# A change to a kernel

A Trainium2 kernel in Tile for eight cores. Each change is traced through the code before it is run; then its result is given, and at the end why.

## The reference

~~~python
import numpy as np
import jax
import jax.numpy as jnp
def _softmax(x, axis=-1):
    return jax.nn.softmax(x, axis=axis)
def _gelu(x):
    return jax.nn.gelu(x, approximate=True)
def _silu(x):
    return jax.nn.silu(x)
def _sigmoid(x):
    return jax.nn.sigmoid(x)
def _layernorm(x, axis=-1, eps=1e-5):
    m = jnp.mean(x, axis=axis, keepdims=True)
    v = jnp.var(x, axis=axis, keepdims=True)
    return (x - m) / jnp.sqrt(v + eps)
def _scatter_add(tgt, idx, src, axis=0):
    return tgt.at[idx].add(src)
def _segment_sum(src, seg, n):
    return jax.ops.segment_sum(src, seg, n)
kernel_name = 'mk_conv_preact_d2_conv_nchw128_485cb5'
def setup_float32(seed: int = 0):
    np.random.seed(seed)
    _w = jnp.asarray
    def _rec_inputs():
        import jax
        import jax.numpy as jnp
        _gk = jax.random.key(0)
        x = -0.000125 + 0.9999 * jax.random.normal(jax.random.fold_in(_gk, 1), (16, 128, 128, 128), jnp.float32)
        return x
    x = _rec_inputs()
    def _L0_conv_setup():
        import jax, jax.numpy as jnp
        import numpy as np
        B, DIM, H, W = (16, 128, 128, 128)
        HID = 2 * DIM
        K = 3
        def _conv1x1(x, w, b):
            return jnp.einsum('bchw,oc->bohw', x, w) + b[None, :, None, None]
        key = jax.random.key(0)
        ks = jax.random.split(key, 10)
        s = 0.05
        return {'x': jax.random.normal(ks[0], (B, DIM, H, W), dtype=jnp.float32), 'w_in': jax.random.normal(ks[1], (HID, DIM), dtype=jnp.float32) * s, 'b_in': jax.random.normal(ks[2], (HID,), dtype=jnp.float32) * s, 'kg_w1': jax.random.normal(ks[3], (HID, HID), dtype=jnp.float32) * s, 'kg_b1': jax.random.normal(ks[4], (HID,), dtype=jnp.float32) * s, 'kg_w2': jax.random.normal(ks[5], (HID * K * K, HID), dtype=jnp.float32) * s, 'kg_b2': jax.random.normal(ks[6], (HID * K * K,), dtype=jnp.float32) * s, 'w_out': jax.random.normal(ks[7], (DIM, HID), dtype=jnp.float32) * s, 'b_out': jax.random.normal(ks[8], (DIM,), dtype=jnp.float32) * s}
    _L0_conv_all = _L0_conv_setup()
    _L0_conv_in = {k: v for k, v in _L0_conv_all.items() if k in ('w_in', 'b_in', 'kg_w1', 'kg_b1', 'kg_w2', 'kg_b2', 'w_out', 'b_out', )}
    del _L0_conv_all
    def _L1_conv_setup():
        import jax, jax.numpy as jnp
        import numpy as np
        B, C, H, W = (4, 128, 256, 256)
        key = jax.random.key(0)
        k = jax.random.split(key, 6)
        x = jax.random.normal(k[0], (B, C, H, W), dtype=jnp.float32)
        freq_mask = jax.random.uniform(k[1], (1, C, 1, 1), dtype=jnp.float32)
        amp_w = jax.random.normal(k[2], (C, C), dtype=jnp.float32) * 0.05
        amp_b = jax.random.normal(k[3], (C,), dtype=jnp.float32) * 0.05
        phase_w = jax.random.normal(k[4], (C, C), dtype=jnp.float32) * 0.05
        phase_b = jax.random.normal(k[5], (C,), dtype=jnp.float32) * 0.05
        return {'x': x, 'freq_mask': freq_mask, 'amp_w': amp_w, 'amp_b': amp_b, 'phase_w': phase_w, 'phase_b': phase_b}
    _L1_conv_all = _L1_conv_setup()
    _L1_conv_in = {k: v for k, v in _L1_conv_all.items() if k in ('freq_mask', 'amp_w', 'amp_b', 'phase_w', 'phase_b', )}
    del _L1_conv_all
    return {
        "x": x,
        "L0_conv_w_in": _L0_conv_in["w_in"],
        "L0_conv_b_in": _L0_conv_in["b_in"],
        "L0_conv_kg_w1": _L0_conv_in["kg_w1"],
        "L0_conv_kg_b1": _L0_conv_in["kg_b1"],
        "L0_conv_kg_w2": _L0_conv_in["kg_w2"],
        "L0_conv_kg_b2": _L0_conv_in["kg_b2"],
        "L0_conv_w_out": _L0_conv_in["w_out"],
        "L0_conv_b_out": _L0_conv_in["b_out"],
        "L1_conv_freq_mask": _L1_conv_in["freq_mask"],
        "L1_conv_amp_w": _L1_conv_in["amp_w"],
        "L1_conv_amp_b": _L1_conv_in["amp_b"],
        "L1_conv_phase_w": _L1_conv_in["phase_w"],
        "L1_conv_phase_b": _L1_conv_in["phase_b"],
    }
def reference_float32(x, L0_conv_w_in, L0_conv_b_in, L0_conv_kg_w1, L0_conv_kg_b1, L0_conv_kg_w2, L0_conv_kg_b2, L0_conv_w_out, L0_conv_b_out, L1_conv_freq_mask, L1_conv_amp_w, L1_conv_amp_b, L1_conv_phase_w, L1_conv_phase_b):
    import jax
    import jax.numpy as jnp
    def _L0_conv_ref(x, w_in, b_in, kg_w1, kg_b1, kg_w2, kg_b2, w_out, b_out):
        import jax, jax.numpy as jnp
        import numpy as np
        B, DIM, H, W = (16, 128, 128, 128)
        HID = 2 * DIM
        K = 3
        def _conv1x1(x, w, b):
            return jnp.einsum('bchw,oc->bohw', x, w) + b[None, :, None, None]
        b, _, h, w = x.shape
        xh = _conv1x1(x, w_in, b_in)
        c = xh.shape[1]
        pooled = jnp.mean(xh, axis=(2, 3))
        hcx = jax.nn.relu(pooled @ kg_w1.T + kg_b1)
        kernels = (hcx @ kg_w2.T + kg_b2).reshape(b, c, K, K)
        x_r = xh.reshape(1, b * c, h, w)
        k_r = kernels.reshape(b * c, 1, K, K)
        y = jax.lax.conv_general_dilated(x_r, k_r, window_strides=(1, 1), padding=((1, 1), (1, 1)), feature_group_count=b * c, dimension_numbers=('NCHW', 'OIHW', 'NCHW'))
        y = y.reshape(b, c, h, w)
        y = y * jnp.tanh(jax.nn.softplus(y))
        return _conv1x1(y, w_out, b_out)
    def _L1_conv_ref(x, freq_mask, amp_w, amp_b, phase_w, phase_b):
        import jax, jax.numpy as jnp
        import numpy as np
        B, C, H, W = (4, 128, 256, 256)
        xf = jnp.fft.fftshift(jnp.fft.fft(x, axis=1), axes=1) * freq_mask
        amp = jnp.einsum('bchw,oc->bohw', xf.real, amp_w) + amp_b[None, :, None, None]
        ph = jnp.einsum('bchw,oc->bohw', xf.imag, phase_w) + phase_b[None, :, None, None]
        xc = jax.lax.complex(amp, ph)
        xi = jnp.fft.ifft(jnp.fft.ifftshift(xc, axes=1), axis=1)
        return jax.nn.relu(jnp.real(xi))
    def _gn(v, G=32, eps=1e-5):
        B_, C_, H_, W_ = v.shape
        g = v.reshape(B_, G, C_ // G, H_, W_)
        m = jnp.mean(g, axis=(2, 3, 4), keepdims=True)
        s = jnp.var(g, axis=(2, 3, 4), keepdims=True)
        return ((g - m) / jnp.sqrt(s + eps)).reshape(v.shape)
    def _ln_c(v, eps=1e-6):
        m = jnp.mean(v, axis=1, keepdims=True)
        s = jnp.var(v, axis=1, keepdims=True)
        return (v - m) / jnp.sqrt(s + eps)
    def _ln_t(v, eps=1e-5):
        m = jnp.mean(v, axis=-1, keepdims=True)
        s = jnp.var(v, axis=-1, keepdims=True)
        return (v - m) / jnp.sqrt(s + eps)
    def _to_tokens(v):
        B_, C_, H_, W_ = v.shape
        return v.reshape(B_, C_, H_ * W_).transpose(0, 2, 1)
    def _from_tokens(t, like):
        B_, C_, H_, W_ = like.shape
        return t.transpose(0, 2, 1).reshape(B_, C_, H_, W_)
    x = x + _L0_conv_ref(_gn(x), L0_conv_w_in, L0_conv_b_in, L0_conv_kg_w1, L0_conv_kg_b1, L0_conv_kg_w2, L0_conv_kg_b2, L0_conv_w_out, L0_conv_b_out)
    x = x + _L1_conv_ref(_gn(x), L1_conv_freq_mask, L1_conv_amp_w, L1_conv_amp_b, L1_conv_phase_w, L1_conv_phase_b)
    return x
_drawn_inputs = setup_float32
def setup_float32(seed=0):
    import zlib
    import numpy as np
    out = dict(_drawn_inputs(seed))
    spreads = {}
    factors = {'L0_conv_b_in': 3.519,
     'L0_conv_kg_w1': 3.404,
     'L0_conv_kg_b1': 2.901,
     'L1_conv_amp_b': 26.813,
     'L1_conv_phase_b': 24.029}
    for name, (base, spread) in spreads.items():
        noise = np.random.default_rng([zlib.crc32(name.encode()), seed]).standard_normal(out[name].shape)
        drawn = base * np.exp(spread * noise) if base else spread * noise
        out[name] = jnp.asarray(drawn.astype(out[name].dtype))
    for name, factor in factors.items():
        out[name] = (out[name] * factor).astype(out[name].dtype)
    return out
def setup_inputs():
    return {k: jnp.asarray(v).astype(jnp.bfloat16) for k, v in setup_float32(0).items()}
def reference(**inputs):
    out = reference_float32(**{k: v.astype(jnp.float32) for k, v in inputs.items()})
    return jax.tree.map(lambda v: v.astype(jnp.bfloat16), out)
~~~

## The kernel

This version passes the check below. Parts that the changes do not touch are left out, as marked.

~~~python
import numpy as np
from concourse import mybir, bass
from concourse.libnrt import PhysicalAddress, get_dma_mask_from_physical
from concourse.replica_groups import logical_to_physical_core_id
BF = mybir.dt.bfloat16
F32 = mybir.dt.float32
AF = mybir.ActivationFunctionType
ALU = mybir.AluOpType
AX = mybir.AxisListType
ET = mybir.EngineType
NI, C, HID, NT = 16, 128, 256, 9
RPC, W = 16, 128
PX = RPC * W
NB, NU = 2, 12
GN_EPS = 1e-5
ALL8 = [list(range(8))]
BATCHES = [(0, 2), (2, 5), (5, 10), (10, 16)]
RING = 10
def input_shard_spec():
    return {}
def _constants():
    k = np.arange(128)
# ... lines 23 to 36 left out
                def val(h, w):
                    hh, ww = 16 * r + h + dy - 1, w + dx - 1
                    return 0.0 if (0 <= hh < 128 and 0 <= ww < 128) else -1.0
# ... lines 40 to 46 left out
def kernel(tc, ins, outs):
# ... lines 48 to 56 left out
    with ExitStack() as es:
        P = lambda name, bufs, **kw: es.enter_context(tc.tile_pool(name=name, bufs=bufs, **kw))
        cp = P("const", 1)
        wk = P("work", 2)
# ... lines 61 to 65 left out
        def small(shape, dt, name, tag=None, bufs=None):
            kw = {} if bufs is None else {"bufs": bufs}
            return sm.tile(shape, dt, name=name, tag=tag or name, **kw)
        def psmall(name):
            return ps.tile([128, 512], F32, name=name, tag="ps")
        E_TOP, E_BOT = ((pid + 7) % 8) * RPC + RPC - 1, ((pid + 1) % 8) * RPC
        xt = {}
        def load_x(i, eng, halo=True):
            xt[i] = cp.tile([128, 18, W], BF, name=f"x{i}", tag="xr", bufs=RING)
            eng.dma_start(out=xt[i][:, 1:17, :], in_=x[i, :, bass.ds(pid * RPC, RPC), :])
            if halo:
                load_halo(i, eng)
        def load_halo(i, eng):
            eng.dma_start(out=xt[i][:, 0, :], in_=x[i, :, bass.ds(E_TOP, 1), :].rearrange("c h w -> c (h w)"))
            eng.dma_start(out=xt[i][:, 17, :], in_=x[i, :, bass.ds(E_BOT, 1), :].rearrange("c h w -> c (h w)"))
        def where(i):
            for bi, (a, b) in enumerate(BATCHES):
                if a <= i < b:
                    return bi, i - a
        lst = [small([128, b - a, 3], F32, f"lst{a}", tag=f"lst{a}", bufs=1) for a, b in BATCHES]
        def xflat(i):
            return xt[i][:, 1:17, :].rearrange("p h w -> p (h w)")
        def stat_sum(i):
            bi, j = where(i)
            junk = wk.tile([128, PX], BF, name=f"jk{i}", tag="e")[:] if i < 2 else xflat(i)
            nc.vector.tensor_scalar(out=junk, in0=xflat(i), scalar1=1.0, scalar2=0.0, op0=ALU.mult, op1=ALU.add, accum_out=lst[bi][:, j, 0:1])
        def stat_sq(i, k, dve=False):
            bi, j = where(i)
            v = xflat(i)[:, k * 1024:(k + 1) * 1024]
            acc_ = lst[bi][:, j, 1 + k:2 + k]
            if dve:
                junk = wk.tile([128, PX], BF, name=f"jk{i}_{k}", tag="e")
                nc.vector.scalar_tensor_tensor(out=junk[:, 0:1024], in0=v, scalar=1.0, in1=v, op0=ALU.mult, op1=ALU.mult, accum_out=acc_)
            else:
                junk = wk.tile([128, 1024], BF, name=f"ja{i}_{k}", tag="jq", bufs=1)
                nc.scalar.activation(out=junk[:], in_=v, func=AF.Square, accum_out=acc_)
        batch_ev = {}
        def batch_exchange(bi):
            a, b = BATCHES[bi]
            n = b - a
            every = small([128, 8, n, 3], F32, f"ev_b{bi}", tag="ev", bufs=1)
            with tc.collective(replica_groups=ALL8, shared_outs=[every[:]], sems=1) as cc:
                cc.remote_dma_broadcast_einops(every[:].rearrange("p r n k -> p r (n k)"), lst[bi][:].rearrange("p n k -> p (n k)"), remote_sem=cc.sems[0], repeat="R p f -> S p R f")
                cc.wait_inc(cc.sems[0], 16, acquire=[every[:]])
            batch_ev[bi] = every
        I32 = mybir.dt.int32
        def rsqrt_of_var(g0, g1, name, n):
            v = small([128, n, 1], F32, f"v_{name}", tag=f"v{n}")
            nc.vector.tensor_tensor(out=v[:], in0=g0, in1=g0, op=ALU.mult)
            nc.vector.tensor_tensor(out=v[:], in0=g1, in1=v[:], op=ALU.subtract)
            nc.vector.tensor_scalar(out=v[:], in0=v[:], scalar1=0.0, scalar2=GN_EPS, op0=ALU.max, op1=ALU.add)
            y = small([128, n, 1], F32, f"s_{name}", tag=f"s{n}")
            t = small([128, n, 1], F32, f"rt_{name}", tag=f"rt{n}")
            nc.vector.tensor_scalar(out=t[:].bitcast(I32), in0=v[:].bitcast(I32), scalar1=1, scalar2=None, op0=ALU.logical_shift_right)
            nc.vector.tensor_scalar(out=y[:].bitcast(I32), in0=t[:].bitcast(I32), scalar1=-1.0, scalar2=float(0x5F3759DF), op0=ALU.mult, op1=ALU.add)
            for _ in range(3):
                nc.vector.tensor_tensor(out=t[:], in0=y[:], in1=y[:], op=ALU.mult)
                nc.vector.scalar_tensor_tensor(out=t[:], in0=t[:], scalar=-0.5, in1=v[:], op0=ALU.mult, op1=ALU.mult)
                nc.vector.scalar_tensor_tensor(out=y[:], in0=t[:], scalar=1.5, in1=y[:], op0=ALU.add, op1=ALU.mult)
            return y
        man = es.enter_context(tc.manual_schedule(engines={ET.PE, ET.Activation, ET.DVE, ET.Pool, ET.SP}))
        load_x(0, nc.sync, halo=False)
        load_x(1, nc.sync, halo=False)
        base = cp.tile([128, 4, 128], F32, name="base")
        nc.scalar.dma_start(out=base[:], in_=base_d[:, :, :])
        win = wk.tile([128, 2, C], BF, name="win", tag="yb0")
        nc.scalar.dma_start(out=win[:], in_=ins["L0_conv_w_in"].rearrange("(h o) c -> o h c", h=2))
        w1 = wk.tile([128, 2, HID], BF, name="w1", tag="yb0")
        nc.scalar.dma_start(out=w1[:], in_=ins["L0_conv_kg_w1"].rearrange("(h o) c -> o h c", h=2))
        w2 = []
        for h in range(2):
            w2.append(wk.tile([128, NT, HID], BF, name=f"w2_{h}", tag="wt"))
            nc.gpsimd.dma_start(out=w2[h][:], in_=ins["L0_conv_kg_w2"].rearrange("(h o t) j -> o h t j", h=2, t=NT)[:, h])
        vec = cp.tile([128, 8], BF, name="vec")
        for j, (nm, n) in enumerate([("L0_conv_b_in", 2), ("L0_conv_kg_b1", 2)]):
            nc.scalar.dma_start(out=vec[:, 2 * j:2 * j + 2], in_=ins[nm].rearrange("(h p) -> p h", h=2))
        binr = cp.tile([16, HID], BF, name="binr")
        nc.gpsimd.dma_start(out=binr[:], in_=ins["L0_conv_b_in"].rearrange("(a n) -> a n", a=1).broadcast_to((16, HID)))
        def load_b2(name, eng):
            t = small([16, 2304], BF, f"b2r_{name}", tag="bk", bufs=1)
            eng.dma_start(out=t[:], in_=ins["L0_conv_kg_b2"].rearrange("(a n) -> a n", a=1).broadcast_to((16, 2304)))
            return t
        b2r0 = load_b2("b0", nc.gpsimd)
        load_halo(0, nc.sync)
        border_f = wk.tile([128, 284], F32, name="border_f", tag="x1", bufs=3)
        nc.sync.dma_start(out=border_f[:], in_=border_d[bass.ds(pid, 1), :, :].rearrange("a p f -> p (a f)"))
        mask = cp.tile([128, 2], F32, name="mask")
        nc.sync.dma_start(out=mask[:], in_=mask_d[bass.ds(pid, 1), :, :].rearrange("a p f -> p (a f)"))
        for j, nm in enumerate(["L0_conv_b_out", "L1_conv_amp_b", "L1_conv_phase_b"]):
            nc.sync.dma_start(out=vec[:, 4 + j:5 + j], in_=ins[nm].rearrange("(p a) -> p a", a=1))
        nc.sync.dma_start(out=vec[:, 7:8], in_=ins["L1_conv_freq_mask"].rearrange("a c b d -> c (a b d)"))
        wout = wk.tile([128, 2, HID], BF, name="wout", tag="x1", bufs=3)
# ... lines 158 to 160 left out
        ones = cp.tile([128, 128], BF, name="ones")
# ... lines 162 to 164 left out
        bkT = [cp.tile([128, HID], BF, name=f"bkT{j}") for j in range(3)]
        for j in range(3):
            nc.vector.memset(bkT[j][:], 0.0)
        identb = cp.tile([128, 128], BF, name="identb")
        nc.vector.tensor_copy(out=identb[:], in_=base[:, 3, :])
        def transpose_blocks(dst, blocks, name, eng):
            pt = pc.tile([128, 4, 128], BF, name=name, tag="pc")
            n = len(blocks)
            for j in range(n):
                nc.tensor.transpose(pt[:, j, :], blocks[j], identb[:])
            if eng is nc.scalar:
                nc.scalar.copy(out=dst, in_=pt[:, 0:n, :])
            else:
                nc.vector.tensor_copy(out=dst, in_=pt[:, 0:n, :])
        winT = cp.tile([128, 2, 128], BF, name="winT")
        w1T = cp.tile([128, 4, 128], BF, name="w1T")
        w2T = cp.tile([128, 36, 128], BF, name="w2T")
        woutT = cp.tile([128, 2, 128], BF, name="woutT")
# ... lines 183 to 198 left out
        vf = cp.tile([128, 8], F32, name="vf")
        nc.vector.tensor_copy(out=vf[:], in_=vec[:])
        border = cp.tile([128, 284], BF, name="border")
        nc.vector.tensor_copy(out=border[:], in_=border_f[:])
        s_all = cp.tile([128, NI], F32, name="s_all")
        kd = {bi: dp.tile([b - a, NU, HID], BF, name=f"kd{a}") for bi, (a, b) in enumerate(BATCHES) if bi}
        bkd = {bi: dp.tile([b - a, NT, HID], BF, name=f"bkd{a}") for bi, (a, b) in enumerate(BATCHES) if bi}
        bps = {}
        def hidden(bi):
# ... lines 208 to 213 left out
            red = small([128, n, 1], F32, f"red_{nm}", tag=f"red{n}")
            nc.vector.tensor_reduce(out=red[:, :, 0], in_=every[:, :, :, 0].rearrange("p r n -> p n r"), axis=AX.X, op=ALU.add)
            g = small([128, n, 3], F32, f"g_{nm}", tag=f"g{n}")
            nc.vector.tensor_reduce(out=g[:], in_=pg[:, 0:24 * n].rearrange("p (r n k) -> p n k r", r=8, k=3), axis=AX.X, op=ALU.add)
            nc.vector.tensor_tensor(out=g[:, :, 1:2], in0=g[:, :, 1:2], in1=g[:, :, 2:3], op=ALU.add)
            s = rsqrt_of_var(g[:, :, 0:1], g[:, :, 1:2], nm, n)
            zf = small([128, n, 1], F32, f"zf_{nm}", tag=f"zf{n}")
            nc.vector.scalar_tensor_tensor(out=zf[:], in0=red[:], scalar=1.0 / (8 * PX), in1=g[:, :, 0:1], op0=ALU.mult, op1=ALU.subtract)
            z = small([128, n, 1], BF, f"z_{nm}", tag=f"z{n}")
            nc.vector.tensor_tensor(out=z[:], in0=zf[:], in1=s[:], op=ALU.mult)
            yield
# ... lines 225 to 239 left out
        def shifted_bias(bi, zm):
            n = BATCHES[bi][1] - BATCHES[bi][0]
            pb = psmall(f"pb_b{bi}")
            nc.tensor.matmul(pb[0:n, 0:HID], lhsT=zm[:, :, 0], rhs=winT[:].rearrange("p h o -> p (h o)"), start=True, stop=True)
            bp = small([16, HID], BF, f"bp_b{bi}", tag="bp", bufs=1)
            nc.vector.tensor_tensor(out=bp[0:n, :], in0=pb[0:n, 0:HID], in1=binr[0:n, :], op=ALU.add)
            bps[bi] = bp
        def batch(bi):
            a, b = BATCHES[bi]
            n = b - a
            nm = f"b{bi}"
            for r in hidden(bi):
                if r is None:
                    yield
            ph, zm = r
            hcx = small([128, 2, n], BF, f"hcx_{nm}", tag=f"hcx{n}")
            for h in range(2):
                nc.vector.tensor_scalar(out=hcx[:, h, :], in0=ph[:, h * n:(h + 1) * n], scalar1=vf[:, 2 + h:3 + h], scalar2=0.0, op0=ALU.add, op1=ALU.max)
            b2r = load_b2(nm, nc.gpsimd)
            yield
            shifted_bias(bi, zm)
            yield
            ksb = small([16, NU, HID], BF, f"ksb_{nm}", tag="ksb", bufs=1)
            b2v = b2r[:].rearrange("p (o t) -> p t o", t=NT)
            for t0 in range(0, NT, 2):
                nt = min(2, NT - t0)
                pk = psmall(f"pk_{nm}_{t0}")
                for jh in range(2):
                    nc.tensor.matmul(pk[0:n, 0:nt * HID], lhsT=hcx[:, jh, :], rhs=w2v[:, jh, t0:t0 + nt], start=(jh == 0), stop=(jh == 1))
                o = t0 if t0 < 6 else t0 + 3
                nc.vector.tensor_tensor(out=ksb[0:n, o:o + nt, :], in0=pk[0:n, 0:nt * HID].rearrange("p (t o) -> p t o", t=nt), in1=b2v[0:n, t0:t0 + nt, :], op=ALU.add)
                yield
            bk = small([16, NT, HID], BF, f"bk_{nm}", tag="bk", bufs=1)
            for q, o in enumerate((0, 3, 9)):
                nc.vector.tensor_tensor(out=bk[0:n, 3 * q:3 * q + 3], in0=ksb[0:n, o:o + 3], in1=bps[bi][0:n, :].rearrange("p (a o) -> p a o", a=1).broadcast_to((n, 3, HID)), op=ALU.mult)
                yield
            nc.sync.dma_start(out=bkd[bi][:], in_=bk[0:n, :, :])
            winograd(ksb[0:n], nm)
            nc.sync.dma_start(out=kd[bi][:], in_=ksb[0:n])
            yield
        def winograd(k, nm):
            n = k.shape[0]
            e02 = small([128, 3, HID], BF, f"e02_{nm}", tag="e02", bufs=1)
            nc.vector.tensor_tensor(out=e02[0:n], in0=k[:, 0:3], in1=k[:, 9:12], op=ALU.add)
            nc.vector.tensor_tensor(out=k[:, 6:9], in0=e02[0:n], in1=k[:, 3:6], op=ALU.subtract)
            nc.vector.tensor_tensor(out=k[:, 3:6], in0=e02[0:n], in1=k[:, 3:6], op=ALU.add)
            nc.vector.tensor_scalar(out=k[:, 3:9], in0=k[:, 3:9], scalar1=0.5, scalar2=None, op0=ALU.mult)
        kbs = {}
        b2d = b2r0[0:1, :].rearrange("p (o t) -> p t o", t=NT)
        def kernel_bias(pts, k, t0, nt):
            nc.tensor.matmul(pts[k][:, 0:nt * HID], lhsT=ones[0:1, :], rhs=b2d[:, t0:t0 + nt, :], start=True, stop=False)
        def direct(i, hb, pts=None, tap_engines="vvvvv"):
            kb = kbs[i] = wk.tile([128, NU, HID], BF, name=f"kb{i}", tag="kb", bufs=1)
# ... lines 293 to 321 left out
        def load_kernels(i):
            bi, j = where(i)
            kbs[i] = wk.tile([128, NU, HID], BF, name=f"kb{i}", tag="kb", bufs=1)
            nc.gpsimd.dma_start(out=kbs[i][:], in_=kd[bi][j:j + 1].broadcast_to((128, NU, HID)))
            nc.gpsimd.dma_start(out=bkT[i % 3][0:NT, :], in_=bkd[bi][j])
        def weight_tensor(i):
            kb = kbs[i]
            ws = wk.tile([128, HID], BF, name=f"ws{i}", tag="ws")
            nc.vector.tensor_scalar(out=ws[:], in0=winT[:].rearrange("p h o -> p (h o)"), scalar1=s_all[:, i:i + 1], scalar2=None, op0=ALU.mult)
            wt = wts[i] = wk.tile([128, NU, HID], BF, name=f"wt{i}", tag="wt")
            eng = nc.vector if i < 3 else nc.gpsimd
            for sl in ((slice(0, 128), slice(128, 256)) if i == 0 else (slice(0, 256),)):
                eng.tensor_tensor(out=wt[:, :, sl], in0=kb[:, :, sl], in1=ws[:, sl].rearrange("p (a o) -> p a o", a=1).broadcast_to((128, NU, sl.stop - sl.start)), op=ALU.mult)
        def weight_bias(i):
            pbias = psmall(f"pbias{i}")
            for h in range(2):
                nc.tensor.matmul(pbias[:, h:h + 1], lhsT=bkT[i % 3][:, h * 128:(h + 1) * 128], rhs=ones[:, 0:1], start=True, stop=True)
            bias = biases[i] = small([128, 2], F32, f"bias{i}", tag="bias")
            nc.vector.tensor_copy(out=bias[:], in_=pbias[:, 0:2])
        ds = {}
        def xform_tiles(i):
            if i not in ds:
                ds[i] = (wk.tile([128, 16, W], BF, name=f"e{i}", tag="e"), wk.tile([128, 2, 8, W], BF, name=f"d{i}", tag="d"))
        def xform_e(i, half):
            xform_tiles(i)
            if half == 0:
                nc.vector.tensor_scalar(out=xt[i][:, 0, :], in0=xt[i][:, 0, :], scalar1=mask[:, 0:1], scalar2=None, op0=ALU.mult)
            else:
                nc.vector.tensor_scalar(out=xt[i][:, 17, :], in0=xt[i][:, 17, :], scalar1=mask[:, 1:2], scalar2=None, op0=ALU.mult)
            a = 8 * half
            nc.vector.tensor_tensor(out=ds[i][0][:, a:a + 8, :], in0=xt[i][:, a:a + 8, :], in1=xt[i][:, a + 2:a + 10, :], op=ALU.subtract)
        def xform_d(i, u, eng):
            xform_tiles(i)
            eng.tensor_tensor(out=ds[i][1][:, u], in0=xt[i][:, 2:17:2, :], in1=xt[i][:, 1:16:2, :], op=ALU.subtract if u else ALU.add)
        hs = {}
        pend = []
        def flush_mish():
            while pend:
                i, b, h, yb = pend.pop()
                nc.scalar.activation(out=yb[:], in_=yb[:], func=AF.Mish, bias=biases[i][:, h:h + 1], scale=1.0)
                hs[i, b, h] = yb
        def conv(i, b, h, fill=()):
            wt, (de, d12) = wts[i], ds[i]
            rows = {0: de[:, 8 * b:8 * b + 8:2, :], 3: de[:, 8 * b + 1:8 * b + 8:2, :], 1: d12[:, 0, 4 * b:4 * b + 4, :], 2: d12[:, 1, 4 * b:4 * b + 4, :]}
            hsl = slice(h * 128, (h + 1) * 128)
            yb = wk.tile([128, 8, W], BF, name=f"yb{i}_{b}_{h}", tag=f"yb{h}")
            bkt = bkT[i % 3][:, hsl]
            m = {}
            for n, u in enumerate((1, 2, 0, 3)):
                pt = pc.tile([128, 4, W], F32, name=f"pc{i}_{b}_{h}_{u}", tag="pc")
                last = 2 if u in (1, 2) else None
                for k, dx in enumerate((1, 0, 2)):
                    lo, hi = max(0, 1 - dx), W - max(0, dx - 1)
                    nc.tensor.matmul(pt[:, :, lo:hi], lhsT=wt[:, u * 3 + dx, hsl], rhs=rows[u][:, :, lo + dx - 1:hi + dx - 1], start=(k == 0), stop=(k == last))
                if u in (1, 2):
                    m[u] = wk.tile([128, 4, W], BF, name=f"m{i}_{b}_{h}_{u}", tag=f"m{u}")
                    nc.scalar.copy(out=m[u][:], in_=pt[:])
                else:
                    par = 0 if u == 0 else 1
                    if u == 0 and b == 0:
                        nc.tensor.matmul(pt[:, 0, 1:W - 1], lhsT=bkt, rhs=border[:, 32:158], start=False, stop=False)
                    if u == 3 and b == NB - 1:
                        nc.tensor.matmul(pt[:, 3, 1:W - 1], lhsT=bkt, rhs=border[:, 158:284], start=False, stop=False)
                    nc.tensor.matmul(pt[:, :, 0:W:W - 1], lhsT=bkt, rhs=border[:, b * 16 + par * 8:b * 16 + par * 8 + 8].rearrange("p (a b) -> p a b", a=4), start=False, stop=True)
                    if u == 0:
                        nc.vector.tensor_tensor(out=yb[:, 0:8:2, :], in0=pt[:], in1=sd[u][:], op=ALU.add)
                    else:
                        nc.vector.tensor_tensor(out=yb[:, 1:8:2, :], in0=sd[u][:], in1=pt[:], op=ALU.subtract)
                if u == 2:
                    flush_mish()
                    sd = {0: wk.tile([128, 4, W], BF, name=f"s{i}_{b}_{h}", tag="s"), 3: wk.tile([128, 4, W], BF, name=f"t{i}_{b}_{h}", tag="t")}
                    nc.vector.tensor_tensor(out=sd[0][:], in0=m[1][:], in1=m[2][:], op=ALU.add)
                    nc.vector.tensor_tensor(out=sd[3][:], in0=m[1][:], in1=m[2][:], op=ALU.subtract)
                for f in fill[n]:
                    f()
            pend.append((i, b, h, yb))
        x1s, acc = {}, {}
        def outproj(i, b, j):
            if b == 0 and j == 0:
                x1s[i] = wk.tile([128, PX], BF, name=f"x1_{i}", tag="x1", bufs=3)
                acc[i] = small([128, 2, 4], F32, f"acc{i}", tag="acc", bufs=4)
            q = 2 * b + j
            pt = po.tile([128, 512], F32, name=f"po{i}_{q}", tag="po")
            for h in range(2):
                nc.tensor.matmul(pt[:], lhsT=woutT[:, h, :], rhs=hs[i, b, h][:].rearrange("p a b -> p (a b)")[:, j * 512:(j + 1) * 512], start=(h == 0), stop=(h == 1))
            x1 = x1s[i][:, q * 512:(q + 1) * 512]
            nc.vector.scalar_tensor_tensor(out=x1, in0=pt[:], scalar=vf[:, 4:5], in1=xt[i][:, 1 + 4 * q:5 + 4 * q, :].rearrange("p a b -> p (a b)"), op0=ALU.add, op1=ALU.add, accum_out=acc[i][:, 0, q:q + 1])
            junk = wk.tile([128, 512], BF, name=f"jq{i}_{q}", tag="jq", bufs=1)
            nc.scalar.activation(out=junk[:], in_=x1, func=AF.Square, accum_out=acc[i][:, 1, q:q + 1])
        evs = {}
        class Exchange:
            def __init__(self, i, j):
                self.i, self.j = i, j
                self.every = None if i is None else small([128, 8, 2, 4], F32, f"evg{i}", tag="evg", bufs=3)
                self.rv = None if j is None else [wk.tile([128, 7, PX // 2], BF, name=f"rv{j}_{b}", tag="recv", bufs=4) for b in range(NB)]
                self.np = 4 if j == NI - 1 else 2
                shared = [t[:] for t in (self.every, *(self.rv or ())) if t is not None]
                self.cm = tc.collective(replica_groups=ALL8, shared_outs=shared, sems=1 + self.np)
                self.cc = self.cm.__enter__()
            def send(self, y):
                cc, rv, j, n = self.cc, self.rv, self.j, self.np
                w = PX // n
                piece = lambda b: rv[b * w // (PX // 2)][:, :, b * w % (PX // 2):b * w % (PX // 2) + w]
                for arm in tc.SwitchCoreId([ET.Pool, ET.SP], n=128):
                    r = arm.logical % 8
                    if r == 0:
                        cc.wait_entry_barrier(synchronizes=[t[:] for t in rv])
                        nc.sync.dma_start(out=out[j, :, 0:RPC, :].rearrange("c h w -> c (h w)"), in_=y[:])
                        for b in range(n):
                            cc.wait_inc(cc.sems[1 + b], 7 * 8, acquire=[piece(b)])
                            o = out[j, :, RPC:128, :].rearrange("c (r h) w -> c r (h w)", r=7)[:, :, b * w:(b + 1) * w]
                            nc.sync.dma_start(out=o, in_=piece(b))
                    else:
                        tgt = logical_to_physical_core_id(arm.logical - r, arm.pa.node_id)
                        pa = PhysicalAddress.from_phys(tgt, node_id=arm.pa.node_id)
                        m = get_dma_mask_from_physical(arm.pa.phys, tgt)
                        bits = [b for b in range(16) if m >> b & 1][:8]
                        for b in range(n):
                            cc.remote_dma(piece(b)[:, r - 1, :], y[:, b * w:(b + 1) * w], remote_sem=cc.sems[1 + b], pid=pa.pnc, routing_id=pa.rid, dma_engine_mask=sum(1 << b for b in bits))
            def stats(self):
                cc, i, every = self.cc, self.i, self.every
                cc.remote_dma_broadcast_einops(every[:].rearrange("p r k q -> p r (k q)"), acc[i][:].rearrange("p k q -> p (k q)"), remote_sem=cc.sems[0], repeat="R p f -> S p R f")
                cc.wait_inc(cc.sems[0], 16, acquire=[every[:]])
                evs[i] = every
            def close(self):
                self.cm.__exit__(None, None, None)
        l1 = {}
        def prep1(i):
            pg = psmall(f"pg_g{i}")
            nc.tensor.matmul(pg[:, 0:64], lhsT=base[:, 2, :], rhs=evs[i][:].rearrange("p r k q -> p (r k q)"), start=True, stop=True)
            g = small([128, 1, 2], F32, f"gg{i}", tag="gg")
            nc.vector.tensor_reduce(out=g[:, 0, :], in_=pg[:, 0:64].rearrange("p (r k q) -> p k r q", r=8, k=2), axis=AX.XY, op=ALU.add)
            s = rsqrt_of_var(g[:, :, 0:1], g[:, :, 1:2], f"g{i}", 1)
            sm_ = small([128, 1], F32, f"smn{i}", tag="smn")
            nc.vector.tensor_tensor(out=sm_[:], in0=s[:, 0, :], in1=g[:, 0, 0:1], op=ALU.mult)
            m1 = small([128, 128], BF, f"m1_{i}", tag="m1")
            nc.vector.tensor_scalar(out=m1[:], in0=mT[:], scalar1=s[:, 0, :], scalar2=None, op0=ALU.mult)
            l1[i] = (m1, sm_)
        def prep2(i):
            m1, sm_ = l1[i]
            pb = psmall(f"pb1_{i}")
            nc.tensor.matmul(pb[:, 0:1], lhsT=mT[:], rhs=sm_[:], start=True, stop=True)
            b1 = small([128, 1], F32, f"b1_{i}", tag="b1")
            nc.vector.tensor_tensor(out=b1[:], in0=c1[:], in1=pb[:, 0:1], op=ALU.subtract)
            l1[i] = (m1, b1)
        def layer1(i, q):
            m1, b1 = l1[i]
            sl = slice(q * 512, (q + 1) * 512)
            pt = po.tile([128, 512], F32, name=f"pl{i}_{q}", tag="po")
            nc.tensor.matmul(pt[:], lhsT=m1[:], rhs=x1s[i][:, sl], start=True, stop=True)
            r = wk.tile([128, 512], BF, name=f"r{i}_{q}", tag="r")
            nc.scalar.activation(out=r[:], in_=pt[:], func=AF.Relu, bias=b1[:], scale=1.0)
            nc.vector.tensor_tensor(out=x1s[i][:, sl], in0=r[:], in1=x1s[i][:, sl], op=ALU.add)
        mT = cp.tile([128, 128], F32, name="mT")
        c1 = cp.tile([128, 1], F32, name="c1")
        def static_l1():
            awpf = wk.tile([128, 4, 128], F32, name="awpf", tag="x1", bufs=3)
            nc.vector.tensor_copy(out=awpf[:, 0:2, :], in_=wout[:, 1, :].rearrange("p (a n) -> p a n", a=2))
            t1 = awpf[:, 2:4, :]
            transpose_blocks(woutT[:], [wout[:, 0, h * 128:(h + 1) * 128] for h in range(2)], "twout", nc.vector)
            yield
            pm = psmall("pm1")
            for a in range(2):
                nc.tensor.matmul(pm[:, a * 128:(a + 1) * 128], lhsT=awpf[:, a, :], rhs=base[:, a, :], start=True, stop=True)
            nc.vector.tensor_scalar(out=t1.rearrange("p a n -> p (a n)"), in0=pm[:, 0:256], scalar1=vf[:, 7:8], scalar2=1.0 / 128, op0=ALU.mult, op1=ALU.mult)
            yield
            pm = psmall("pm2")
            for a in range(2):
                nc.tensor.matmul(pm[:, 0:128], lhsT=base[:, a, :], rhs=t1[:, a, :], start=(a == 0), stop=(a == 1))
            nc.vector.tensor_copy(out=mT[:], in_=pm[:, 0:128])
            abpb = cp.tile([128, 2], F32, name="abpb")
            nc.vector.tensor_scalar(out=abpb[:, 0:1], in0=vf[:, 5:6], scalar1=1.0 / 128, scalar2=None, op0=ALU.mult)
            nc.vector.tensor_scalar(out=abpb[:, 1:2], in0=vf[:, 6:7], scalar1=-1.0 / 128, scalar2=None, op0=ALU.mult)
            yield
            pm = psmall("pm3")
            for a in range(2):
                nc.tensor.matmul(pm[:, 0:1], lhsT=base[:, a, :], rhs=abpb[:, a:a + 1], start=(a == 0), stop=(a == 1))
            nc.vector.tensor_copy(out=c1[:], in_=pm[:, 0:1])
            yield
        F = lambda f, *a: (lambda: f(*a))
# ... lines 502 to 505 left out
        pts = [pc.tile([128, 512], F32, name=f"pk0_{k}", tag="pc") for k in range(5)]
# ... lines 507 to 515 left out
        for img in range(2):
            hb.append(cp.tile([128, 2, 128], BF, name=f"hb{img}"))
# ... lines 518 to 521 left out
        for _ in range(5):
            next(d0)
        for _ in d0:
# ... lines 525 to 527 left out
        exs = {}
        def open_ex(i):
            exs[i] = Exchange(i if i < NI else None, i - 1 if i > 0 else None)
        def exchange(p):
            exs[p].stats()
            if p > 0:
                exs[p].send(x1s[p - 1])
            exs[p].close()
        from collections import defaultdict
        plan = [defaultdict(list) for _ in range(NI)]
        def put(i, s, *fs):
            if i < NI:
                plan[i][s].extend(fs)
        def put_steps(i, s, make, n):
            box = []
            def step():
                if not box:
                    box.append(make())
                next(box[0], None)
            for k in range(n):
                put(i + (s + k) // 16, (s + k) % 16, step)
            return i + (s + n) // 16, (s + n) % 16
        def put_stat(i, s, j):
            put(i, s, F(stat_sum, j), F(stat_sq, j, 0))
            put(i, s + 1, F(stat_sq, j, 1))
# ... lines 553 to 556 left out
        put_steps(0, 2, lambda: direct(1, hb[1], None, "sssss"), 10)
        put_steps(0, 6, static_l1, 4)
        put(0, 12, F(weight_tensor, 1))
        put(0, 14, F(weight_bias, 1))
        li, ls = put_steps(0, 11, lambda: batch(1), 13)
        put(1, 10, F(load_kernels, 2))
        put(1, 15, F(weight_tensor, 2), F(weight_bias, 2), F(load_kernels, 3))
        put_stat(0, 14, 5)
        put_stat(1, 2, 6)
# ... lines 566 to 568 left out
        put_steps(2, 10, lambda: batch(2), 13)
# ... lines 570 to 575 left out
        put_steps(7, 10, lambda: batch(3), 13)
        for i in range(NI):
            p = i - 1
            if 2 <= i < NI - 1:
                put(i, 0, F(weight_tensor, i + 1))
                put(i, 1, F(weight_bias, i + 1))
            if i > 1:
                for k, s in enumerate((2, 3, 6, 7)):
                    put(i, s, F(layer1, i - 2, k))
            if i > 0:
                put(i, 4, F(outproj, p, 1, 0))
                put(i, 5, F(outproj, p, 1, 1))
                put(i, 7, F(exchange, p))
            if i == 2:
                put(i, 7, F(batch_exchange, 2))
            if i == 7:
                put(i, 7, F(batch_exchange, 3))
            if i + 1 < NI:
                put(i, 7, F(xform_d, i + 1, 0, nc.gpsimd), F(xform_d, i + 1, 1, nc.gpsimd))
                put(i, 9, F(xform_e, i + 1, 0))
                put(i, 11, F(xform_e, i + 1, 1))
            put(i, 8, F(open_ex, i))
            put(i, 12, F(outproj, i, 0, 0))
            put(i, 13, F(outproj, i, 0, 1))
            if i > 0:
                put(i, 12, F(prep1, p))
                put(i, 15, F(prep2, p))
            if 1 <= i and i + 9 < NI:
                put(i, 12, F(load_x, i + 9, nc.sync))
            if 1 < i + 2 < NI and i != 0:
                if i > 1 or i + 2 > 2:
                    i > 1 and put(i, 7, F(load_kernels, i + 2))
        for i in range(NI):
            for k, (b, h) in enumerate(((0, 0), (0, 1), (1, 0), (1, 1))):
                conv(i, b, h, [plan[i][4 * k + n] for n in range(4)])
        p = NI - 1
        flush_mish()
        outproj(p, 1, 0)
        outproj(p, 1, 1)
        for q in range(4):
            layer1(p - 1, q)
        exchange(p)
        open_ex(NI)
        prep1(p)
        prep2(p)
        for q in range(4):
            layer1(p, q)
        exs[NI].send(x1s[p])
        exs[NI].close()
~~~

## The check

Each version is built for the chip and then run in the instruction-level simulator with its race detector on. The run must end, and the outputs must be finite and agree with the reference within bounds. A version can fail by a data race, a semaphore race, a deadlock, NaN or inf, wrong values, a read of memory that it has not written, or a refusal by the build. The simulator fills memory that was never written with NaN and refuses most reads of bytes that still belong to an earlier tile. Tile gives a tile its slot at its first write; tiles of one tag take their slots in the order in which the code first writes them, while other ready work may be reordered; a deadlock over slots is found when the kernel is built. The race detector takes semaphore waits and drains, with what follows from them, as order. Queue order serves between TensorE's matmuls and transposes, except in the row-tile case below; on another engine it does not order a compute instruction's write after an earlier compute instruction's read, whatever the distance. It also counts as data races, when nothing orders them, two engines on one PSUM bank and 32-partition quadrant, reads included; two matmuls from different row tiles of one tiling mode into one bank and quadrant; and two Pool instructions in which different Q7 cores both read or both write the same 16 partitions, the cores being counted from each operand's start partition. A wait on an engine's compute instruction covers its earlier compute instructions. Most reads of SBUF or PSUM bytes last written under another tensor's name are refused, padding included.

## Change 1, to the kernel above

~~~diff
--- before.py
+++ after.py
@@ -109,20 +109,49 @@
                 cc.wait_inc(cc.sems[0], 16, acquire=[every[:]])
             batch_ev[bi] = every
         I32 = mybir.dt.int32
-        def rsqrt_of_var(g0, g1, name, n):
+        clock = [0]
+        due = {}
+        chains = []
+        def defer(k, f):
+            due.setdefault(clock[0] + k, []).append(f)
+        def run_slot(fs):
+            clock[0] += 1
+            for f in due.pop(clock[0], []):
+                f()
+            for f in fs:
+                f()
+        def tick():
+            while chains:
+                if next(chains[0], "end") != "end":
+                    return
+                chains.pop(0)
+        def finish_chains():
+            while chains:
+                tick()
+        def drain():
+            while due:
+                run_slot(())
+            finish_chains()
+        def rsqrt_of_var(y, g0, g1, name, n):
             v = small([128, n, 1], F32, f"v_{name}", tag=f"v{n}")
+            t = small([128, n, 1], F32, f"rt_{name}", tag=f"rt{n}")
             nc.vector.tensor_tensor(out=v[:], in0=g0, in1=g0, op=ALU.mult)
+            yield
             nc.vector.tensor_tensor(out=v[:], in0=g1, in1=v[:], op=ALU.subtract)
+            yield
             nc.vector.tensor_scalar(out=v[:], in0=v[:], scalar1=0.0, scalar2=GN_EPS, op0=ALU.max, op1=ALU.add)
-            y = small([128, n, 1], F32, f"s_{name}", tag=f"s{n}")
-            t = small([128, n, 1], F32, f"rt_{name}", tag=f"rt{n}")
+            yield
             nc.vector.tensor_scalar(out=t[:].bitcast(I32), in0=v[:].bitcast(I32), scalar1=1, scalar2=None, op0=ALU.logical_shift_right)
+            yield
             nc.vector.tensor_scalar(out=y[:].bitcast(I32), in0=t[:].bitcast(I32), scalar1=-1.0, scalar2=float(0x5F3759DF), op0=ALU.mult, op1=ALU.add)
+            yield
             for _ in range(3):
                 nc.vector.tensor_tensor(out=t[:], in0=y[:], in1=y[:], op=ALU.mult)
+                yield
                 nc.vector.scalar_tensor_tensor(out=t[:], in0=t[:], scalar=-0.5, in1=v[:], op0=ALU.mult, op1=ALU.mult)
+                yield
                 nc.vector.scalar_tensor_tensor(out=y[:], in0=t[:], scalar=1.5, in1=y[:], op0=ALU.add, op1=ALU.mult)
-            return y
+                yield
         man = es.enter_context(tc.manual_schedule(engines={ET.PE, ET.Activation, ET.DVE, ET.Pool, ET.SP}))
         load_x(0, nc.sync, halo=False)
         load_x(1, nc.sync, halo=False)
@@ -216,7 +245,15 @@
             g = small([128, n, 3], F32, f"g_{nm}", tag=f"g{n}")
             nc.vector.tensor_reduce(out=g[:], in_=pg[:, 0:24 * n].rearrange("p (r n k) -> p n k r", r=8, k=3), axis=AX.X, op=ALU.add)
             nc.vector.tensor_tensor(out=g[:, :, 1:2], in0=g[:, :, 1:2], in1=g[:, :, 2:3], op=ALU.add)
-            s = rsqrt_of_var(g[:, :, 0:1], g[:, :, 1:2], nm, n)
+            s = small([128, n, 1], F32, f"s_{nm}", tag=f"s{n}")
+            if bi == 0:
+                for _ in rsqrt_of_var(s, g[:, :, 0:1], g[:, :, 1:2], nm, n):
+                    pass
+            else:
+                chains.append(rsqrt_of_var(s, g[:, :, 0:1], g[:, :, 1:2], nm, n))
+                for _ in range(3):
+                    yield
+                finish_chains()
             zf = small([128, n, 1], F32, f"zf_{nm}", tag=f"zf{n}")
             nc.vector.scalar_tensor_tensor(out=zf[:], in0=red[:], scalar=1.0 / (8 * PX), in1=g[:, :, 0:1], op0=ALU.mult, op1=ALU.subtract)
             z = small([128, n, 1], BF, f"z_{nm}", tag=f"z{n}")
@@ -329,7 +366,7 @@
             ws = wk.tile([128, HID], BF, name=f"ws{i}", tag="ws")
             nc.vector.tensor_scalar(out=ws[:], in0=winT[:].rearrange("p h o -> p (h o)"), scalar1=s_all[:, i:i + 1], scalar2=None, op0=ALU.mult)
             wt = wts[i] = wk.tile([128, NU, HID], BF, name=f"wt{i}", tag="wt")
-            eng = nc.vector if i < 3 else nc.gpsimd
+            eng = nc.vector if i in (0, 1, 2, 3, 5, 6, 10) else nc.gpsimd
             for sl in ((slice(0, 128), slice(128, 256)) if i == 0 else (slice(0, 256),)):
                 eng.tensor_tensor(out=wt[:, :, sl], in0=kb[:, :, sl], in1=ws[:, sl].rearrange("p (a o) -> p a o", a=1).broadcast_to((128, NU, sl.stop - sl.start)), op=ALU.mult)
         def weight_bias(i):
@@ -360,6 +397,12 @@
                 i, b, h, yb = pend.pop()
                 nc.scalar.activation(out=yb[:], in_=yb[:], func=AF.Mish, bias=biases[i][:, h:h + 1], scale=1.0)
                 hs[i, b, h] = yb
+        def output_row(yb, u, pt, sd):
+            if u == 0:
+                nc.vector.tensor_tensor(out=yb[:, 0:8:2, :], in0=pt[:], in1=sd[u][:], op=ALU.add)
+            else:
+                nc.vector.tensor_tensor(out=yb[:, 1:8:2, :], in0=sd[u][:], in1=pt[:], op=ALU.subtract)
+            tick()
         def conv(i, b, h, fill=()):
             wt, (de, d12) = wts[i], ds[i]
             rows = {0: de[:, 8 * b:8 * b + 8:2, :], 3: de[:, 8 * b + 1:8 * b + 8:2, :], 1: d12[:, 0, 4 * b:4 * b + 4, :], 2: d12[:, 1, 4 * b:4 * b + 4, :]}
@@ -383,17 +426,15 @@
                     if u == 3 and b == NB - 1:
                         nc.tensor.matmul(pt[:, 3, 1:W - 1], lhsT=bkt, rhs=border[:, 158:284], start=False, stop=False)
                     nc.tensor.matmul(pt[:, :, 0:W:W - 1], lhsT=bkt, rhs=border[:, b * 16 + par * 8:b * 16 + par * 8 + 8].rearrange("p (a b) -> p a b", a=4), start=False, stop=True)
-                    if u == 0:
-                        nc.vector.tensor_tensor(out=yb[:, 0:8:2, :], in0=pt[:], in1=sd[u][:], op=ALU.add)
-                    else:
-                        nc.vector.tensor_tensor(out=yb[:, 1:8:2, :], in0=sd[u][:], in1=pt[:], op=ALU.subtract)
-                if u == 2:
+                    defer(1, lambda u=u, pt=pt: output_row(yb, u, pt, sd))
+                if u == 0:
                     flush_mish()
                     sd = {0: wk.tile([128, 4, W], BF, name=f"s{i}_{b}_{h}", tag="s"), 3: wk.tile([128, 4, W], BF, name=f"t{i}_{b}_{h}", tag="t")}
                     nc.vector.tensor_tensor(out=sd[0][:], in0=m[1][:], in1=m[2][:], op=ALU.add)
+                    tick()
                     nc.vector.tensor_tensor(out=sd[3][:], in0=m[1][:], in1=m[2][:], op=ALU.subtract)
-                for f in fill[n]:
-                    f()
+                    tick()
+                run_slot(fill[n])
             pend.append((i, b, h, yb))
         x1s, acc = {}, {}
         def outproj(i, b, j):
@@ -405,9 +446,14 @@
             for h in range(2):
                 nc.tensor.matmul(pt[:], lhsT=woutT[:, h, :], rhs=hs[i, b, h][:].rearrange("p a b -> p (a b)")[:, j * 512:(j + 1) * 512], start=(h == 0), stop=(h == 1))
             x1 = x1s[i][:, q * 512:(q + 1) * 512]
-            nc.vector.scalar_tensor_tensor(out=x1, in0=pt[:], scalar=vf[:, 4:5], in1=xt[i][:, 1 + 4 * q:5 + 4 * q, :].rearrange("p a b -> p (a b)"), op0=ALU.add, op1=ALU.add, accum_out=acc[i][:, 0, q:q + 1])
-            junk = wk.tile([128, 512], BF, name=f"jq{i}_{q}", tag="jq", bufs=1)
-            nc.scalar.activation(out=junk[:], in_=x1, func=AF.Square, accum_out=acc[i][:, 1, q:q + 1])
+            def residual():
+                nc.vector.scalar_tensor_tensor(out=x1, in0=pt[:], scalar=vf[:, 4:5], in1=xt[i][:, 1 + 4 * q:5 + 4 * q, :].rearrange("p a b -> p (a b)"), op0=ALU.add, op1=ALU.add, accum_out=acc[i][:, 0, q:q + 1])
+                tick()
+            def square():
+                junk = wk.tile([128, 512], BF, name=f"jq{i}_{q}", tag="jq", bufs=1)
+                nc.scalar.activation(out=junk[:], in_=x1, func=AF.Square, accum_out=acc[i][:, 1, q:q + 1])
+            defer(1, residual)
+            defer(2, square)
         evs = {}
         class Exchange:
             def __init__(self, i, j):
@@ -446,32 +492,41 @@
             def close(self):
                 self.cm.__exit__(None, None, None)
         l1 = {}
-        def prep1(i):
+        def prep_chain(i):
             pg = psmall(f"pg_g{i}")
             nc.tensor.matmul(pg[:, 0:64], lhsT=base[:, 2, :], rhs=evs[i][:].rearrange("p r k q -> p (r k q)"), start=True, stop=True)
             g = small([128, 1, 2], F32, f"gg{i}", tag="gg")
             nc.vector.tensor_reduce(out=g[:, 0, :], in_=pg[:, 0:64].rearrange("p (r k q) -> p k r q", r=8, k=2), axis=AX.XY, op=ALU.add)
-            s = rsqrt_of_var(g[:, :, 0:1], g[:, :, 1:2], f"g{i}", 1)
+            s = small([128, 1, 1], F32, f"sg{i}", tag="s1")
+            yield
+            yield from rsqrt_of_var(s, g[:, :, 0:1], g[:, :, 1:2], f"g{i}", 1)
             sm_ = small([128, 1], F32, f"smn{i}", tag="smn")
             nc.vector.tensor_tensor(out=sm_[:], in0=s[:, 0, :], in1=g[:, 0, 0:1], op=ALU.mult)
+            yield
             m1 = small([128, 128], BF, f"m1_{i}", tag="m1")
             nc.vector.tensor_scalar(out=m1[:], in0=mT[:], scalar1=s[:, 0, :], scalar2=None, op0=ALU.mult)
             l1[i] = (m1, sm_)
+        def prep1(i):
+            chains.append(prep_chain(i))
         def prep2(i):
+            finish_chains()
             m1, sm_ = l1[i]
             pb = psmall(f"pb1_{i}")
             nc.tensor.matmul(pb[:, 0:1], lhsT=mT[:], rhs=sm_[:], start=True, stop=True)
             b1 = small([128, 1], F32, f"b1_{i}", tag="b1")
-            nc.vector.tensor_tensor(out=b1[:], in0=c1[:], in1=pb[:, 0:1], op=ALU.subtract)
             l1[i] = (m1, b1)
+            defer(1, lambda: nc.vector.tensor_tensor(out=b1[:], in0=c1[:], in1=pb[:, 0:1], op=ALU.subtract))
         def layer1(i, q):
             m1, b1 = l1[i]
-            sl = slice(q * 512, (q + 1) * 512)
+            x1 = x1s[i][:, q * 512:(q + 1) * 512]
             pt = po.tile([128, 512], F32, name=f"pl{i}_{q}", tag="po")
-            nc.tensor.matmul(pt[:], lhsT=m1[:], rhs=x1s[i][:, sl], start=True, stop=True)
+            nc.tensor.matmul(pt[:], lhsT=m1[:], rhs=x1, start=True, stop=True)
             r = wk.tile([128, 512], BF, name=f"r{i}_{q}", tag="r")
-            nc.scalar.activation(out=r[:], in_=pt[:], func=AF.Relu, bias=b1[:], scale=1.0)
-            nc.vector.tensor_tensor(out=x1s[i][:, sl], in0=r[:], in1=x1s[i][:, sl], op=ALU.add)
+            def add():
+                nc.vector.tensor_tensor(out=x1, in0=r[:], in1=x1, op=ALU.add)
+                tick()
+            defer(1, lambda: nc.scalar.activation(out=r[:], in_=pt[:], func=AF.Relu, bias=b1[:], scale=1.0))
+            defer(2, add)
         mT = cp.tile([128, 128], F32, name="mT")
         c1 = cp.tile([128, 1], F32, name="c1")
         def static_l1():
@@ -528,8 +583,9 @@
         exs = {}
         def open_ex(i):
             exs[i] = Exchange(i if i < NI else None, i - 1 if i > 0 else None)
-        def exchange(p):
+        def exchange_stats(p):
             exs[p].stats()
+        def exchange_send(p):
             if p > 0:
                 exs[p].send(x1s[p - 1])
             exs[p].close()
@@ -558,67 +614,83 @@
         put_steps(0, 6, static_l1, 4)
         put(0, 12, F(weight_tensor, 1))
         put(0, 14, F(weight_bias, 1))
-        li, ls = put_steps(0, 11, lambda: batch(1), 13)
-        put(1, 10, F(load_kernels, 2))
+        li, ls = put_steps(0, 6, lambda: batch(1), 17)
+        put(1, 8, F(load_kernels, 2))
         put(1, 15, F(weight_tensor, 2), F(weight_bias, 2), F(load_kernels, 3))
         put_stat(0, 14, 5)
         put_stat(1, 2, 6)
         put_stat(1, 6, 7)
         put_stat(1, 13, 8)
         put_stat(2, 2, 9)
-        put_steps(2, 10, lambda: batch(2), 13)
+        put_steps(2, 15, lambda: batch(2), 17)
+        put(3, 15, F(load_kernels, 5))
         put_stat(4, 2, 10)
         put_stat(4, 10, 11)
         put_stat(5, 2, 12)
         put_stat(5, 10, 13)
         put_stat(6, 2, 14)
         put_stat(7, 2, 15)
-        put_steps(7, 10, lambda: batch(3), 13)
+        put_steps(7, 15, lambda: batch(3), 17)
+        put(8, 15, F(load_kernels, 10))
         for i in range(NI):
             p = i - 1
-            if 2 <= i < NI - 1:
-                put(i, 0, F(weight_tensor, i + 1))
-                put(i, 1, F(weight_bias, i + 1))
-            if i > 1:
-                for k, s in enumerate((2, 3, 6, 7)):
-                    put(i, s, F(layer1, i - 2, k))
             if i > 0:
                 put(i, 4, F(outproj, p, 1, 0))
                 put(i, 5, F(outproj, p, 1, 1))
-                put(i, 7, F(exchange, p))
+            if i > 1:
+                put(i, 3, F(prep2, i - 2))
+                for k, s in enumerate((6, 7, 8, 9)):
+                    put(i, s, F(layer1, i - 2, k))
+            if i > 0:
+                put(i, 8, F(exchange_stats, p))
+                put(i, 12, F(exchange_send, p))
+                put(i, 15, F(prep1, p))
             if i == 2:
-                put(i, 7, F(batch_exchange, 2))
+                put(i, 12, F(batch_exchange, 2))
             if i == 7:
-                put(i, 7, F(batch_exchange, 3))
+                put(i, 12, F(batch_exchange, 3))
             if i + 1 < NI:
-                put(i, 7, F(xform_d, i + 1, 0, nc.gpsimd), F(xform_d, i + 1, 1, nc.gpsimd))
-                put(i, 9, F(xform_e, i + 1, 0))
-                put(i, 11, F(xform_e, i + 1, 1))
-            put(i, 8, F(open_ex, i))
+                put(i, 8, F(xform_d, i + 1, 0, nc.gpsimd), F(xform_d, i + 1, 1, nc.gpsimd))
+                put(i, 10, F(xform_e, i + 1, 0))
+                put(i, 13, F(xform_e, i + 1, 1))
+            put(i, 12, F(open_ex, i))
             put(i, 12, F(outproj, i, 0, 0))
             put(i, 13, F(outproj, i, 0, 1))
-            if i > 0:
-                put(i, 12, F(prep1, p))
-                put(i, 15, F(prep2, p))
             if 1 <= i and i + 9 < NI:
-                put(i, 12, F(load_x, i + 9, nc.sync))
-            if 1 < i + 2 < NI and i != 0:
-                if i > 1 or i + 2 > 2:
-                    i > 1 and put(i, 7, F(load_kernels, i + 2))
+                put(i, 13, F(load_x, i + 9, nc.sync))
+            if i in (2, 4, 5, 9):
+                put(i, 5, F(weight_tensor, i + 1))
+                put(i, 6, F(weight_bias, i + 1))
+            elif 2 <= i < NI - 1:
+                put(i, 0, F(weight_tensor, i + 1))
+                put(i, 1, F(weight_bias, i + 1))
+            if 1 < i and i + 2 < NI and i not in (3, 8):
+                put(i, 8, F(load_kernels, i + 2))
         for i in range(NI):
             for k, (b, h) in enumerate(((0, 0), (0, 1), (1, 0), (1, 1))):
                 conv(i, b, h, [plan[i][4 * k + n] for n in range(4)])
         p = NI - 1
+        run_slot(())
+        prep2(p - 1)
         flush_mish()
         outproj(p, 1, 0)
         outproj(p, 1, 1)
+        run_slot(())
+        run_slot(())
+        exchange_stats(p)
         for q in range(4):
             layer1(p - 1, q)
-        exchange(p)
+            run_slot(())
+        drain()
+        exchange_send(p)
         open_ex(NI)
         prep1(p)
+        finish_chains()
         prep2(p)
+        drain()
         for q in range(4):
             layer1(p, q)
+            run_slot(())
+        drain()
         exs[NI].send(x1s[p])
         exs[NI].close()
~~~

### Trace

1. The diff, hunk by hunk.
 - Helpers `defer`, `run_slot`, `tick`, `finish_chains` and `drain` are added. `rsqrt_of_var` becomes a generator that takes `y`.
 - `hidden`: batches 1 to 3 queue the chain, yield three times, then finish it.
 - `weight_tensor`: images 3, 5, 6 and 10 move from Pool to DVE.
 - `conv`: `output_row` is deferred; `flush_mish` and the `sd` sums move from u=2 to u=0.
 - `outproj`, `prep1`, `prep2`, `layer1`: the work after each matmul is deferred (tags po, jq, r, s1, ps).
 - `exchange` splits into stats and send; the plan slots and the tail move.

2. How late is a deferred call? `run_slot` increments `clock`, pops that entry, then runs the fills. `conv` calls `defer(1, ...)` before its own `run_slot`, so with clock c the entry is c+1 and it runs in the same slot. A `defer(1)` inside a fill runs in the next slot, ahead of that slot's fills.

3. Does `output_row` see `sd`, and does it run before Mish? For u=0, `sd` is assigned before `run_slot(fill[2])`, which runs the row. The u=3 row runs in `run_slot(fill[3])`, before `pend.append`. `u` and `pt` are bound as defaults; `yb` and `sd` belong to one `conv` call. The next `conv` flushes at its n=2. Both rows of `yb` are thus written before Mish.

4. Is `hs` still set in time? `outproj(i,0,*)` at slot 12 needs `hs[i,0,1]`, flushed at slot 10. `outproj(p,1,*)` at slot 4 needs `hs[p,1,1]`, flushed at slot 2. For the last image `flush_mish()` precedes `outproj(p,1,0)`. Every key exists. Tag yb1: image i+1's (1,1) writes at slot 14, after the old tile's reads at slots 4 and 5.

5. The later flush crosses `weight_bias`: for i=3, `bias4` is copied in slot 1, while Mish (2,1,1), which reads `bias2`, comes at slot 2. If tag bias has two slots (the pool line is left out), can the copy and the Mish wait on each other? The copy on DVE would wait for Mish on ACT. Mish needs its `yb` rows, from the previous conv, and the ACT copies m1 and m2 in front of it; those need the PE u=1 and u=2 groups, ahead of `pbias` on PE. Nothing there depends on a DVE instruction after the copy. This is a stall, not a cycle.

6. `outproj`: fill slot 4 makes the matmuls, slot 5 the residual, slot 6 the square; for j=1 they are 5, 6, 7. `exchange_stats` at slot 8 therefore finds all four `acc` columns written. For j=0 and 1 of b=0 the slots are 12 to 15. In a slot the residual precedes the next po matmul, so two po tiles never pile up, except in the tail, where two `outproj` calls precede the `run_slot`. Even with one slot there, the second matmul waits only for a residual that needs only the first.

7. `layer1` at 6, 7, 8, 9: the last Relu is at 10, the last add at 11. Send is at 12, so `x1s[p-1]` is final. At slot 8 the due list is add q0 and Relu q1: the add's `r` was written at slot 7. Tag x1 has three slots: `x1_i` is first written at slot 13 of image i, and `x1_{i-3}` was sent in image i-1. No reader is left behind.

8. Chains: `prep1(p)` is put at slot 15, and the ticks advance it. `prep2` at slot 3 of the next image calls `finish_chains` before reading `l1`. The `b1` subtraction runs at slot 4, before `layer1` at 6. `s`, `v` and `rt` are written in generator order; `y` is first written by the integer step and then read. `tick` is never called inside a chain, so no generator is re-entered. `m1` of the previous image is last read by slot 9, before the new one at slot 15 or later.

9. PSUM tag ps: `pb` now lives from slot 3 to the due list of slot 4. Can another ps user wedge between? Batch steps are put earlier, so they precede `prep2` in slot 3; the subtraction precedes the fills of slot 4. A tick ahead of the subtraction could start a `pg`, but `finish_chains` left no prep chain and `prep1` comes only at 15. `pg` is reduced in the step that writes it. Part of `hidden` is left out, so a `ph` held across slots cannot be checked.

10. Batches: three extra yields meet 17 steps in place of 13. Batch 1 ends at (1,6), `load_kernels(2)` is at (1,8). Batch 2 runs (2,15) to (3,15), and `load_kernels(5)` is put after it in that slot. Batch 3 ends at (8,15), with `load_kernels(10)` behind it. Tag kb has one slot: `weight_tensor(5)` is at (4,5) and load 6 at (4,8); `weight_tensor(10)` is at (9,5) and load 11 at (9,8). Each load follows the read it replaces. `bkT[(i+2)%3]` was last read in image i-1.

11. Batch 1 now starts at (0,6), inside `direct(1)` (slots 2 to 11). `load_b2` takes the single bk slot that `b2r0` holds, near slot 10, and `kernel_bias` reads `b2r0`. The Pool DMA would wait for any remaining PE read; the first DVE reader of the new `b2r` comes about slot 12, after `direct` is done. No cycle shows in the printed lines. The placing of `batch_exchange(1)` is left out; it has to come before (0,6).

12. Collectives: in slot 12 the order is send and close, `batch_exchange` (images 2 and 7), then `open_ex`. Nothing nests, and stats precede send inside each exchange on every core. `every` has three slots and is read by slot 3 of the second image after it. Stats 9 and 15 finish at (2,3) and (7,3), before their batch exchanges. `load_x(i+9)` at 13 reuses the ring entry of x{i-1}, whose last residual is at slot 6.

13. DVE for `weight_tensor` takes legal SBUF operands that all start at partition 0, and no tag grows. PSUM is touched only by PE, ACT and DVE; the Trainium skill's PSUM page says that GpSimd may not touch it, and Pool keeps only `xform_d` and the remaining weight products.

14. Tail: the first `run_slot` flushes any leftovers, two more complete residuals and squares before stats(15). Each `layer1(14)` is followed by a slot, then `drain()` before send. `prep2(15)` follows `finish_chains`, and `drain()` writes `b1` before `layer1(15)`. The last drain precedes the last send.

15. Weighing: no printed access loses its producer. The riskiest is the bias copy ahead of Mish, closed by Mish depending on no later DVE work. The remaining doubt is the unseen place of `batch_exchange(1)` and the held tiles in `hidden` and `direct`, which would show as a refusal or a slot deadlock. The forecast is a pass.

Verdict before the run: it passes the check (chance of passing: 77 in 100).

### Result

The version passed the check.

## Why change 1 passed

A near version produced NaN or inf:

~~~text
concourse.bass_interp.WorkerFailure: Worker process crashed during simulation: 3 (exit code 1), 8 (exit code 1)
Worker 3 raised bass_rust.NonfiniteError: kd2_279 has 393216 nan elements, 100%
(The other workers' errors are in this exception's `raised`, and on stderr.)
~~~

From that version to this one:

~~~diff
--- before.py
+++ after.py
@@ -252,5 +252,5 @@
             else:
                 chains.append(rsqrt_of_var(s, g[:, :, 0:1], g[:, :, 1:2], nm, n))
-                for _ in range(6):
+                for _ in range(3):
                     yield
                 finish_chains()
@@ -615,6 +615,6 @@
         put(0, 12, F(weight_tensor, 1))
         put(0, 14, F(weight_bias, 1))
-        li, ls = put_steps(0, 11, lambda: batch(1), 13)
-        put(1, 10, F(load_kernels, 2))
+        li, ls = put_steps(0, 6, lambda: batch(1), 17)
+        put(1, 8, F(load_kernels, 2))
         put(1, 15, F(weight_tensor, 2), F(weight_bias, 2), F(load_kernels, 3))
         put_stat(0, 14, 5)
@@ -623,5 +623,5 @@
         put_stat(1, 13, 8)
         put_stat(2, 2, 9)
-        put_steps(2, 14, lambda: batch(2), 17)
+        put_steps(2, 15, lambda: batch(2), 17)
         put(3, 15, F(load_kernels, 5))
         put_stat(4, 2, 10)
@@ -631,5 +631,6 @@
         put_stat(6, 2, 14)
         put_stat(7, 2, 15)
-        put_steps(7, 14, lambda: batch(3), 19)
+        put_steps(7, 15, lambda: batch(3), 17)
+        put(8, 15, F(load_kernels, 10))
         for i in range(NI):
             p = i - 1
@@ -664,5 +665,5 @@
                 put(i, 0, F(weight_tensor, i + 1))
                 put(i, 1, F(weight_bias, i + 1))
-            if 1 < i and i + 2 < NI and i != 3:
+            if 1 < i and i + 2 < NI and i not in (3, 8):
                 put(i, 8, F(load_kernels, i + 2))
         for i in range(NI):
~~~

The weakest place is the step budget of `batch`. `put_steps(..., n)` calls `next(box[0], None)` exactly n times, and whatever a generator has left after that is never issued. `batch` writes `kd[bi]` in the piece before its last `yield`. The printed yields number 12: one in `hidden` after `z`, one after `load_b2`, one after `shifted_bias`, five in the `t0` loop, three in the `bk` loop and the last. The passing kernel managed with 13 steps, so the unprinted part of `hidden` adds at most one. Change 1 adds `for _ in range(3): yield`, which makes 15 or 16. `put_steps(0, 6, lambda: batch(1), 17)` covers that and ends at (1,6), before `put(1, 8, F(load_kernels, 2))`.

The near version had `range(6)`, so 18 or 19 steps, against `put_steps(0, 11, lambda: batch(1), 13)`. The generator stopped before `nc.sync.dma_start(out=kd[bi][:], in_=ksb[0:n])`, and `kd2` was never written. The message fits: 393216 is 128 x 12 x 256, the broadcast read of one image's kernels in `load_kernels`, all NaN. The rule comes from the code, and the NaN fill from the check's text. That image 2's load is the read reported is likely; the message names only `kd2`.

On a chip. No chip run of this version is shown, and a pass in the simulator leaves that open.

The trace in hindsight. The forecast was right. Step 10 came closest to deciding it: "three extra yields meet 17 steps in place of 13". It checked where the steps end and that the loads follow, but never counted the yields of `batch` against 17; the count is 15 or 16. Step 15 put the main risk on the bias copy ahead of Mish, not on the step budget. Steps 9, 11 and 15 left the unprinted parts of `hidden` and `direct` and the place of `batch_exchange(1)` open; for this check the pass settles those doubts. The two-slot bias tag in step 5 was an assumption, since the pool line is left out.

To carry over. When yields are added to a generator that a plan advances a fixed number of times, count its yields up to the last write that others read, compare that with the number of steps, and check that the final step comes before the first reader.
